# A change to a kernel

A Trainium2 kernel in Tile for eight cores. Each change is traced through the code before it is run; then its result is given, and at the end why.

## The inputs

From the reference program:

~~~python
kernel_name = 'mk_xattn_ffn_d1_seqx_r4_626ebd'
~~~

The reference program's inputs, by name, type and shape, before any split over the cores:

~~~text
x: bfloat16 [2, 512, 512]
ctx_512: bfloat16 [2, 1024, 128]
L0_xattn_Wq: bfloat16 [2048, 512]
L0_xattn_w_kc_q: bfloat16 [16, 128, 384]
L0_xattn_w_kc_kv: bfloat16 [16, 128, 128]
L0_xattn_W_qr: bfloat16 [16, 384, 64]
L0_xattn_W_kr: bfloat16 [16, 128, 64]
L0_xattn_Wo: bfloat16 [512, 2048]
L0_ffn_gate_w: bfloat16 [2048, 512]
L0_ffn_gate_b: bfloat16 [2048]
L0_ffn_val_w: bfloat16 [2048, 512]
L0_ffn_val_b: bfloat16 [2048]
L0_ffn_out_w: bfloat16 [512, 2048]
L0_ffn_out_b: bfloat16 [512]
~~~

## The kernel

This version passes the check below.

~~~python
import ml_dtypes
import numpy as np
import concourse.bass as bass
import concourse.tile as tile
from concourse import mybir
from concourse.libnrt import PhysicalAddress, logical_to_physical_core_id
from concourse.kernels.custom_comms.operand import get_peer_info
BF = mybir.dt.bfloat16
F8 = mybir.dt.float8e4
F32 = mybir.dt.float32
OP = mybir.AluOpType
AF = mybir.ActivationFunctionType
AX = mybir.AxisListType
ET = mybir.EngineType
HS = ("core_b", "hbm")
ALL = ("core_a", "core_b", "hbm")
ZLO = 1e-20
ZHI = 1e30
GE = (ET.PE, ET.DVE, ET.Activation, ET.Pool, ET.SP)
MAGIC = 12582912.0
GROUP = [list(range(8))]
def input_shard_spec():
    return {
        "x": ("core_a", None, None),
        "ctx_512": ("core_a", None, None),
        "L0_xattn_Wq": (HS, None),
        "L0_xattn_w_kc_q": (HS, None, None),
        "L0_xattn_w_kc_kv": (HS, None, None),
        "L0_xattn_W_qr": (HS, None, None),
        "L0_xattn_W_kr": (HS, None, None),
        "L0_xattn_Wo": (None, HS),
        "L0_ffn_gate_w": (ALL, None),
        "L0_ffn_val_w": (ALL, None),
        "L0_ffn_out_w": (None, ALL),
    }
def _q_tables():
    inv = (1.0 / 10000.0 ** (np.arange(0, 384, 2, dtype=np.float32) / np.float32(384))).astype(np.float32)
    f = np.arange(512, dtype=np.float32)[:, None] * inv[None, :]
    sin = np.repeat(np.sin(f), 2, axis=-1).T
    cos = np.repeat(np.cos(f), 2, axis=-1).T
    sp = np.concatenate([sin[192:], -sin[:192]], axis=0)
    t = np.stack([cos.reshape(3, 128, 512), sp.reshape(3, 128, 512)])
    return np.ascontiguousarray(t.transpose(2, 1, 0, 3)).astype(ml_dtypes.bfloat16)
def _kv_tables():
    inv = (1.0 / 10000.0 ** (np.arange(0, 128, 2, dtype=np.float32) / np.float32(128))).astype(np.float32)
    f = np.arange(1024, dtype=np.float32)[:, None] * inv[None, :]
    sin = np.repeat(np.sin(f), 2, axis=-1)
    cos = np.repeat(np.cos(f), 2, axis=-1)
    sg = np.concatenate([-sin[:, :64], sin[:, 64:]], axis=1)
    t = np.stack([cos, sg]).reshape(2, 128, 8, 128)
    return np.ascontiguousarray(t.transpose(1, 0, 2, 3)).astype(ml_dtypes.bfloat16)
def _route(arm, r):
    lg = arm.logical - arm.logical % 8 + r
    pa = PhysicalAddress.from_phys(logical_to_physical_core_id(lg, arm.node_id_4), node_id=arm.node_id_4)
    return get_peer_info(arm.pa, pa)
def _some_engines(mask, n, start):
    bits = [i for i in range(16) if mask >> i & 1]
    return sum(1 << bits[(start + k) % len(bits)] for k in range(n))
def kernel(tc: tile.TileContext, ins: dict, outs: list) -> None:
    nc = tc.nc
    V, A, T, G, SP = nc.vector, nc.scalar, nc.tensor, nc.gpsimd, nc.sync
    out = outs[0]
    qtab_d = nc.inline_tensor(_q_tables(), name="qtab")
    kvtab_d = nc.inline_tensor(_kv_tables(), name="kvtab")
    ident_d = nc.inline_tensor(np.eye(128).astype(ml_dtypes.bfloat16), name="identc")
    with (
        tc.tile_pool(name="w", bufs=1) as W,
        tc.tile_pool(name="work", bufs=2) as K,
        tc.tile_pool(name="ptp", bufs=4) as PTP,
        tc.tile_pool(name="ps_s", bufs=3, space=bass.MemoryType.PSUM) as PS,
        tc.tile_pool(name="ps_a", bufs=1, space=bass.MemoryType.PSUM) as PA,
        tc.tile_pool(name="ps_c", bufs=3, space=bass.MemoryType.PSUM) as PC,
        tc.manual_schedule(engines={ET.PE, ET.DVE, ET.Activation, ET.SP, ET.Pool}),
    ):
        xt = W.tile([128, 4, 512], BF, name="xt", tag="e6")
        xr = ins["x"][0, :, :].rearrange("(t p) d -> p t d", p=128)
        ident = W.tile([128, 128], BF, name="ident")
        wq = W.tile([128, 4, 512], BF, name="wq", tag="e7")
        wqs = ins["L0_xattn_Wq"][:, :].rearrange("(h p) d -> p h d", p=128)
        wqr = W.tile([128, 4, 3, 64], BF, name="wqr")
        wkr = W.tile([128, 4, 64], BF, name="wkr")
        wkcq = W.tile([128, 4, 384], BF, name="wkcq", tag="e9")
        wkcqs = ins["L0_xattn_w_kc_q"][:, :, :].rearrange("h k q -> k h q")
        ctx = W.tile([128, 8, 128], BF, name="ctx")
        kvtab = W.tile([128, 2, 8, 128], BF, name="kvtab_s", tag="e8")
        qtab = W.tile([128, 3, 2, 512], BF, name="qtab_s", tag="e1")
        SP.dma_start(out=xt[:, 0, :], in_=xr[:, 0, :])
        A.dma_start(out=xt[:, 1, :], in_=xr[:, 1, :])
        SP.dma_start(out=wq[:, 0, :], in_=wqs[:, 0, :])
        A.dma_start(out=ident[:], in_=ident_d[:])
        SP.dma_start(out=xt[:, 2, :], in_=xr[:, 2, :])
        A.dma_start(out=xt[:, 3, :], in_=xr[:, 3, :])
        SP.dma_start(out=ctx[:], in_=ins["ctx_512"][0, :, :].rearrange("(p b) d -> p b d", p=128))
        SP.dma_start(out=wqr[:], in_=ins["L0_xattn_W_qr"][:, :, :].rearrange("h (p c) r -> p h c r", c=3))
        SP.dma_start(out=wkr[:], in_=ins["L0_xattn_W_kr"][:, :, :].rearrange("h d r -> d h r"))
        SP.dma_start(out=kvtab[:], in_=kvtab_d[:])
        SP.dma_start(out=wkcq[:, 0, :], in_=wkcqs[:, 0, :])
        for c in range(3):
            SP.dma_start(out=qtab[:, c, :, :], in_=qtab_d[:, c, :, :])
        SP.dma_start(out=wq[:, 1:4, :], in_=wqs[:, 1:4, :])
        SP.dma_start(out=wkcq[:, 1:4, :], in_=wkcqs[:, 1:4, :])
        wgv = W.tile([128, 2, 2, 512], BF, name="wgv", tag="e2")
        for i, n in enumerate(("L0_ffn_gate_w", "L0_ffn_val_w")):
            SP.dma_start(out=wgv[:, i, :, :], in_=ins[n][:, :].rearrange("(j p) d -> p j d", p=128))
        wout = W.tile([128, 4, 256], BF, name="wout")
        SP.dma_start(out=wout[:], in_=ins["L0_ffn_out_w"][:, :].rearrange("(o p) h -> p o h", p=128))
        wkv = W.tile([128, 4, 128], BF, name="wkv")
        SP.dma_start(out=wkv[:], in_=ins["L0_xattn_w_kc_kv"][:, :, :].rearrange("h k d -> k h d"))
        wo = W.tile([128, 4, 512], BF, name="wo")
        SP.dma_start(out=wo[:], in_=ins["L0_xattn_Wo"][:, :].rearrange("(o p) h -> p o h", p=128))
        pid = SP.partition_id()
        grp = SP.snap(pid % 4)
        xown = W.tile([128, 512], BF, name="xown")
        SP.dma_start(out=xown[:], in_=ins["x"][0, bass.ds(grp * 128, 128), :])
        gbr = W.tile([128, 1024], BF, name="gbr")
        vb = W.tile([128, 1024], BF, name="vb")
        vbr = W.tile([128, 1024], BF, name="vbr")
        ob = W.tile([128, 512], BF, name="ob")
        SP.dma_start(out=ob[:], in_=ins["L0_ffn_out_b"][:].unsqueeze(0).partition_broadcast(128))
        SP.dma_start(out=gbr[:], in_=ins["L0_ffn_gate_b"][1024:2048].unsqueeze(0).partition_broadcast(128))
        SP.dma_start(out=vbr[:], in_=ins["L0_ffn_val_b"][1024:2048].unsqueeze(0).partition_broadcast(128))
        SP.dma_start(out=vb[:], in_=ins["L0_ffn_val_b"][0:1024].unsqueeze(0).partition_broadcast(128))
        negh = W.tile([128, 4], F32, name="negh")
        V.memset(negh[:], -0.5)
        onesf = W.tile([128, 128], F32, name="onesf")
        V.memset(onesf[:], 1.0)
        c128 = W.tile([128, 1], F32, name="c128")
        V.memset(c128[:], 128.0 / 127.0)
        wz = W.tile([128, 512], BF, name="wz")
        V.memset(wz[:], 0.0)
        kvr = W.tile([128, 8, 136], BF, name="kvr")
        G.memset(kvr[:, :, 128:129], 1.0)
        dum = W.tile([128, 1], F32, name="dum")
        A.activation(out=dum[:], in_=negh[:, 0:1], func=AF.Exp)
        def psc(dt=F32):
            return PC.tile([128, 512] if dt == F32 else [128, 1024], dt, tag="c", name="psc")
        def warm(n, m=512, pool=None):
            if pool is None:
                wp = PA.tile([128, 512], F32, tag="av", name="wp")
            else:
                wp = PS.tile([128, 512], F32, tag="sc", name="wp")
            for _ in range(n):
                T.matmul(wp[:, 0:m], lhsT=wz[:, 0:128], rhs=wz[:, 0:m], start=True, stop=True)
        def a4(ap, a=4):
            return ap.rearrange("p (a b) -> p a b", a=a)
        def ecopy(eng, dst, srct):
            if eng is A:
                A.copy(out=dst, in_=srct)
            else:
                V.tensor_copy(out=dst, in_=srct)
        wqc = W.tile([128, 4, 512], BF, name="wqc", tag="e5")
        wqT = W.tile([128, 4, 512], BF, name="wqT")
        wqrT = W.tile([128, 2, 448], BF, name="wqrT")
        wkrT = W.tile([128, 2, 128], BF, name="wkrT")
        wfold = W.tile([128, 4, 6, 128], BF, name="wfold")
        woT = W.tile([128, 4, 512], BF, name="woT")
        vo = W.tile([128, 2052], BF, name="vo")
        wom = W.tile([128, 4], F32, name="wom")
        wob = W.tile([128, 4], BF, name="wob")
        starts = [0, 128, 256, 192, 320, 64]
        def wq_tr(h, eng=None):
            pt = psc(BF)
            for d in range(4):
                T.transpose(pt[:, d * 128 : (d + 1) * 128], wqc[:, h, d * 128 : (d + 1) * 128], ident[:])
            if eng is V:
                V.tensor_copy(out=wqT[:, :, h * 128 : (h + 1) * 128], in_=a4(pt[:, 0:512]))
            else:
                A.copy(out=wqT[:, :, h * 128 : (h + 1) * 128], in_=a4(pt[:, 0:512]))
        def rope_tr(p, eng):
            pt = psc(BF)
            for c in range(3):
                for j in range(2):
                    T.transpose(
                        pt[64 * j : 64 * j + 64, c * 128 : (c + 1) * 128], wqr[:, 2 * p + j, c, :], ident[:]
                    )
            T.transpose(
                pt[:, 384:512], wkr[:, 2 * p : 2 * p + 2, :].rearrange("p h r -> p (h r)"), ident[:]
            )
            ecopy(eng, wqrT[:, p, 0:384].rearrange("p (a c) -> p c a", c=3), a4(pt[:, 0:384], 3))
            ecopy(eng, wkrT[:, p, :], pt[:, 384:512])
            V.tensor_copy(out=wqrT[:, p, 384:448], in_=wqrT[:, p, 0:64])
        def fold(h, eng):
            lo = 64 * (h % 2)
            for part in range(2):
                pf = psc()
                for c in range(3):
                    s0 = starts[part * 3 + c]
                    T.matmul(
                        pf[:, c * 128 : (c + 1) * 128],
                        lhsT=wqrT[lo : lo + 64, h // 2, s0 : s0 + 128],
                        rhs=wkrT[lo : lo + 64, h // 2, :], start=True, stop=True,
                    )
                dst = wfold[:, h, part * 3 : part * 3 + 3, :]
                if eng is A:
                    A.copy(out=dst, in_=a4(pf[:, 0:384], 3))
                else:
                    V.tensor_copy(out=dst, in_=a4(pf[:, 0:384], 3))
        def vo_tr(h):
            pt = psc(BF)
            for o in range(4):
                T.transpose(pt[:, o * 128 : (o + 1) * 128], wo[:, o, h * 128 : (h + 1) * 128], ident[:])
            hs = slice(h, h + 1)
            A.activation(out=woT[:, h, :], in_=pt[:, 0:512], func=AF.Identity, accum_out=wom[:, hs])
            V.tensor_scalar(out=wob[:, hs], in0=wom[:, hs], scalar1=1.0 / 512, scalar2=None, op0=OP.mult)
            V.tensor_scalar(out=wom[:, hs], in0=wom[:, hs], scalar1=-1.0 / 512, scalar2=None, op0=OP.mult)
            V.tensor_scalar(out=woT[:, h, :], in0=woT[:, h, :], scalar1=wom[:, hs], scalar2=None, op0=OP.add)
        def vo_mm(h, eng):
            pf = psc()
            T.matmul(pf[:], lhsT=wkv[:, h, :], rhs=woT[:, h, :], start=True, stop=True)
            ecopy(eng, vo[:, h * 512 : (h + 1) * 512], pf[:])
        def vo_mean():
            pf = PS.tile([128, 512], F32, tag="sc", name="pvm")
            for h in range(4):
                T.matmul(pf[:, h : h + 1], lhsT=wkv[:, h, :], rhs=wob[:, h : h + 1], start=True, stop=True)
            V.tensor_copy(out=vo[:, 2048:2052], in_=pf[:, 0:4])
        mvx = W.tile([128, 2], F32, name="mvx")
        ones2 = W.tile([128, 256], BF, name="ones2")
        nmT = W.tile([128, 128], BF, name="nmT")
        nm2 = W.tile([128, 2], BF, name="nm2")
        def x_stat():
            st = K.tile([128, 6], F32, name="st")
            V.bn_stats(out=st[:], in_=xown[:])
            V.bn_aggr(out=mvx[:], in_=st[:])
            V.tensor_scalar(out=nm2[:, 0:1], in0=mvx[:, 0:1], scalar1=-1.0, scalar2=None, op0=OP.mult)
            V.scalar_tensor_tensor(
                out=nm2[:, 1:2], in0=mvx[:, 0:1], scalar=-1.0, in1=nm2[:, 0:1], op0=OP.mult, op1=OP.subtract
            )
        def fall_zero():
            for f in range(2):
                G.memset(fall[f][:], 0.0)
        def x_row():
            pn = psc(BF)
            T.transpose(pn[0:2, 0:128], nm2[:], ident[:])
            V.tensor_copy(out=nmT[0:2, :], in_=pn[0:2, 0:128])
        lnT = W.tile([128, 4, 512], BF, name="lnT", tag="f1")
        qpT = W.tile([128, 4, 512], BF, name="qpT")
        st_q = {}
        def qhk(h):
            pq = psc()
            for d in range(4):
                T.matmul(
                    pq[:], lhsT=wqT[:, d, h * 128 : (h + 1) * 128], rhs=lnT[:, d, :], start=d == 0, stop=d == 3
                )
            qT = K.tile([128, 512], BF, name="qT")
            A.copy(out=qT[:], in_=pq[:])
            st_q["qT"] = qT
            st_q["u"] = K.tile([128, 3, 2, 512], BF, name="u")
        def qbig(h, c):
            pb = psc()
            T.matmul(pb[:], lhsT=wkcq[:, h, c * 128 : (c + 1) * 128], rhs=st_q["qT"][:], start=True, stop=True)
            qb = K.tile([128, 512], BF, name="qb", tag="qT" if c == 2 else "qb")
            A.copy(out=qb[:], in_=pb[:])
            for k in range(2):
                V.tensor_tensor(out=st_q["u"][:, c, k, :], in0=qb[:], in1=qtab[:, c, k, :], op=OP.mult)
        def qrot(h, cs):
            if 0 in cs:
                st_q["pq2"] = psc()
            pq2 = st_q["pq2"]
            for c in cs:
                for k in range(2):
                    T.matmul(
                        pq2[:], lhsT=wfold[:, h, k * 3 + c, :], rhs=st_q["u"][:, c, k, :],
                        start=k + c == 0, stop=k + c == 3,
                    )
            if 2 in cs:
                V.tensor_tensor(out=qpT[:, h, :], in0=pq2[:], in1=rbc[:], op=OP.mult)
        mv = W.tile([128, 4, 2], F32, name="mv")
        ve = W.tile([128, 4], F32, name="ve")
        rstd = W.tile([128, 4], F32, name="rstd")
        rbc = W.tile([128, 512], F32, name="rbc")
        def ln_stats(t):
            st = K.tile([128, 6], F32, name="st")
            V.bn_stats(out=st[:], in_=xt[:, t, :])
            V.bn_aggr(out=mv[:, t, :], in_=st[:])
        def ln_rstd():
            V.tensor_scalar(out=ve[:], in0=mv[:, :, 1], scalar1=1e-5, scalar2=None, op0=OP.add)
            G.tensor_tensor(out=rstd[:], in0=ve[:], in1=negh[:], op=OP.pow)
        rhl = W.tile([128, 2, 4], BF, name="rhl")
        def ln_split():
            V.tensor_copy(out=rhl[:, 0, :], in_=rstd[:])
            V.tensor_tensor(out=rhl[:, 1, :], in0=rstd[:], in1=rhl[:, 0, :], op=OP.subtract)
        def ln_bcast():
            pr = st_q["pr"] = PA.tile([128, 512], F32, tag="av", name="pr")
            for t in range(4):
                for k in range(2):
                    T.matmul(
                        pr[:, t * 128 : (t + 1) * 128], lhsT=rhl[:, k, t : t + 1].broadcast_to([128, 128]),
                        rhs=ident[:], start=k == 0, stop=k == 1,
                    )
        def x_tr(t):
            pt = psc(BF)
            for d in range(4):
                T.transpose(pt[:, d * 128 : (d + 1) * 128], xt[:, t, d * 128 : (d + 1) * 128], ident[:])
            A.copy(out=lnT[:, :, t * 128 : (t + 1) * 128], in_=a4(pt[:, 0:512]))
        pq0 = PS.tile([128, 512], F32, tag="sc", name="pq0")
        def qhk0(t):
            for d in range(4):
                T.matmul(
                    pq0[:, t * 128 : (t + 1) * 128], lhsT=wqT[:, d, 0:128], rhs=lnT[:, d, t * 128 : (t + 1) * 128],
                    start=d == 0, stop=d == 3,
                )
        ln_stats(0)
        ln_stats(1)
        stw = K.tile([128, 6], F32, name="st")
        mvw = W.tile([128, 2], F32, name="mvw")
        V.bn_stats(out=stw[:], in_=wq[:, 0, :])
        V.bn_aggr(out=mvw[:], in_=stw[:])
        V.tensor_scalar(out=wqc[:, 0, :], in0=wq[:, 0, :], scalar1=mvw[:, 0:1], scalar2=None, op0=OP.subtract)
        ln_stats(2)
        ln_stats(3)
        ln_rstd()
        kt = W.tile([128, 8, 128], BF, name="kt")
        kc = W.tile([128, 8, 128], BF, name="kc")
        G.tensor_tensor(out=kt[:, :, 0:64], in0=ctx[:, :, 64:128], in1=kvtab[:, 1, :, 0:64], op=OP.mult)
        fall = [W.tile([128, 8, 256], BF, name="fall%d" % f) for f in range(2)]
        warm(6)
        x_tr(0)
        x_tr(1)
        warm(1)
        x_tr(2)
        wq_tr(0)
        x_tr(3)
        warm(1)
        for t in range(4):
            qhk0(t)
        st_q["qT"] = K.tile([128, 512], BF, name="qT")
        st_q["u"] = K.tile([128, 3, 2, 512], BF, name="u")
        A.copy(out=st_q["qT"][:], in_=pq0[:])
        V.tensor_tensor(out=kt[:, :, 64:128], in0=ctx[:, :, 0:64], in1=kvtab[:, 1, :, 64:128], op=OP.mult)
        V.tensor_tensor(out=kc[:], in0=ctx[:], in1=kvtab[:, 0, :, :], op=OP.mult)
        ln_split()
        rope_tr(0, A)
        warm(1)
        V.tensor_tensor(out=kvr[:, :, 0:128], in0=kc[:], in1=kt[:], op=OP.add)
        kvrT = W.tile([128, 1024], BF, name="kvrT")
        qbig(0, 0)
        qbig(0, 1)
        qbig(0, 2)
        ln_bcast()
        fold(0, A)
        pk = PS.tile([128, 1024], BF, tag="sc", name="pk")
        for b in range(8):
            T.transpose(pk[:, b * 128 : (b + 1) * 128], kvr[:, b, 0:128], ident[:])
        A.copy(out=kvrT[:, 0:512], in_=pk[:, 0:512])
        A.copy(out=rbc[:], in_=st_q["pr"][:])
        mvh = W.tile([128, 4, 2], F32, name="mvh")
        def wq_mean(h):
            st = K.tile([128, 6], F32, name="st")
            V.bn_stats(out=st[:], in_=wq[:, h, :])
            V.bn_aggr(out=mvh[:, h, :], in_=st[:])
        def wq_sub(h, eng):
            eng.tensor_scalar(out=wqc[:, h, :], in0=wq[:, h, :], scalar1=mvh[:, h, 0:1], scalar2=None, op0=OP.subtract)
        def wq_center(h, eng):
            wq_mean(h)
            wq_sub(h, eng)
        wq_mean(1)
        qrot(0, (0, 1))
        qrot(0, (2,))
        wq_sub(1, V)
        A.copy(out=kvrT[:, 512:1024], in_=pk[:, 512:1024])
        rope_tr(1, A)
        wq_center(2, G)
        hlT = W.tile([128, 256], BF, name="hlT")
        G.memset(ones2[:], 1.0)
        G.memset(nmT[:], 0.0)
        G.memset(hlT[:], 0.0)
        wsrc = (wgv[:, 0, :, :], wgv[:, 1, :, :], wout[:, :, :])
        asum = W.tile([128, 3], F32, name="asum")
        hp = W.tile([128, 3], F32, name="hp")
        hn = W.tile([128, 3], F32, name="hn")
        gsc = W.tile([128, 3], F32, name="gsc")
        wgvT = W.tile([128, 2, 4, 256], BF, name="wgvT")
        woutT = W.tile([128, 2, 512], BF, name="woutT")
        wgvA = [W.tile([128, 8, 4, 256], BF, name="wgvA%d" % i) for i in range(2)]
        woutA = W.tile([128, 8, 2, 512], BF, name="woutA")
        def gam_sum(i, eng):
            if eng is A:
                junk = K.tile([128, 1024], BF, name="junk", tag="ka")
                A.activation(
                    out=junk[:], in_=wsrc[i].rearrange("p a b -> p (a b)"), func=AF.Abs,
                    accum_out=asum[:, i : i + 1],
                )
                return
            V.tensor_reduce(
                out=asum[:, i : i + 1], in_=wsrc[i].rearrange("p a b -> p (a b)"), axis=AX.X, op=OP.add,
                apply_absolute_value=True,
            )
        gall = W.tile([16, 8, 3], F32, name="gall")
        def gam_send():
            pg = psc()
            T.matmul(pg[0:16, 0:3], lhsT=onesf[:, 0:16], rhs=asum[:], start=True, stop=True)
            gs = W.tile([16, 3], F32, name="gs")
            V.tensor_copy(out=gs[:], in_=pg[0:16, 0:3])
            with tc.collective(replica_groups=GROUP, shared_outs=[gall[:]], sems=1) as cc:
                inc = cc.remote_dma_broadcast_einops(
                    gall[:], gs[:], remote_sem=cc.sems[0], repeat="R p f -> S p R f"
                )
                cc.wait_inc(cc.sems[0], inc, acquire=[gall[:]])
        def gam_get():
            pg2 = psc()
            T.matmul(
                pg2[:, 0:24], lhsT=onesf[0:16, :], rhs=gall[:].rearrange("p a b -> p (a b)"), start=True, stop=True
            )
            gam = W.tile([128, 3], F32, name="gam")
            V.tensor_reduce(out=gam[:], in_=pg2[:, 0:24].rearrange("p (r f) -> p f r", f=3), axis=AX.X, op=OP.add)
            V.tensor_scalar(
                out=gam[:], in0=gam[:], scalar1=1.0 / (16 * 2048 * 512), scalar2=1e-5, op0=OP.mult, op1=OP.max
            )
            V.tensor_scalar(out=hp[:], in0=gam[:], scalar1=0.5, scalar2=None, op0=OP.mult)
            V.tensor_scalar(out=hn[:], in0=gam[:], scalar1=-0.5, scalar2=None, op0=OP.mult)
            V.tensor_scalar(out=gsc[:], in0=gam[:], scalar1=1.0 / 127.0, scalar2=None, op0=OP.mult)
        st_w = {}
        def tern_q(i):
            sf = wsrc[i].rearrange("p a b -> p (a b)")
            lo = K.tile([128, 1024], BF, name="tlo", tag="ka")
            hi = K.tile([128, 1024], BF, name="thi", tag="kc")
            qw = K.tile([128, 1024], BF, name="qw", tag="kb")
            V.tensor_scalar(out=lo[:], in0=sf, scalar1=hn[:, i : i + 1], scalar2=None, op0=OP.is_lt)
            V.tensor_scalar(out=hi[:], in0=sf, scalar1=hp[:, i : i + 1], scalar2=None, op0=OP.is_gt)
            V.tensor_tensor(out=qw[:], in0=hi[:], in1=lo[:], op=OP.subtract)
            st_w[i] = qw
        def tern_t(i, eng):
            qw = st_w[i]
            pt = psc(BF) if i < 2 else PA.tile([128, 1024], BF, tag="av", name="pt2")
            if i < 2:
                for d in range(4):
                    for j in range(2):
                        T.transpose(
                            pt[:, d * 256 + j * 128 : d * 256 + (j + 1) * 128],
                            qw[:, j * 512 + d * 128 : j * 512 + (d + 1) * 128], ident[:],
                        )
                ecopy(eng, wgvT[:, i, :, :].rearrange("p a b -> p (a b)"), pt[:])
            else:
                for j in range(2):
                    for o in range(4):
                        T.transpose(
                            pt[:, j * 512 + o * 128 : j * 512 + (o + 1) * 128],
                            qw[:, o * 256 + j * 128 : o * 256 + (j + 1) * 128], ident[:],
                        )
                st_w["pt2"] = pt
        def tern_e2(j):
            A.copy(out=woutT[:, j, :], in_=st_w["pt2"][:, 512 * j : 512 * j + 512])
        ctxA = W.tile([128, 4, 3, 128], BF, name="ctxA")
        ctxB = W.tile([128, 512], BF, name="ctxB")
        zA = W.tile([128, 3, 4], F32, name="zA")
        st_a = {}
        def S(h, lb):
            sc = PS.tile([128, 512], F32, tag="sc", name="sc")
            T.matmul(sc[:], lhsT=kvrT[:, lb * 128 : (lb + 1) * 128], rhs=qpT[:, h, :], start=True, stop=True)
            pe = PTP.tile([128, 512], BF, name="pe")
            A.activation(out=pe[:], in_=sc[:], func=AF.Exp)
            st_a[lb] = pe
        def AV(h, lb):
            if lb == 0:
                st_a["av"] = PA.tile([128, 4, 256], F32, tag="av", name="av")
            av = st_a["av"]
            for sb in range(4):
                T.matmul(
                    av[:, sb, 0:129], lhsT=st_a[lb][:, sb * 128 : (sb + 1) * 128], rhs=kvr[:, lb, 0:129],
                    start=lb == 0 and sb % 2 == 0, stop=lb == 7 and sb % 2 == 1,
                )
        def norm(h):
            av = st_a["av"]
            rz = K.tile([128, 4], F32, name="rz")
            V.reciprocal(out=rz[:], in_=av[:, :, 128])
            if h == 3:
                guard(av[:, :, 128], 4, "b")
            cn = K.tile([128, 4, 128], BF, name="cn")
            for f in range(2) if h == 3 else [slice(0, 4)]:
                fs = slice(2 * f, 2 * f + 2) if h == 3 else f
                n = 2 if h == 3 else 4
                V.tensor_tensor(
                    out=cn[:, fs, :], in0=av[:, fs, 0:128],
                    in1=rz[:, fs].unsqueeze(2).broadcast_to([128, n, 128]), op=OP.mult,
                )
            if h < 3:
                V.tensor_copy(out=zA[:, h, :], in_=av[:, :, 128])
            st_a["cn"] = cn
        def cn_tr(h):
            pt = psc(BF)
            for sb in range(4):
                T.transpose(pt[:, sb * 128 : (sb + 1) * 128], st_a["cn"][:, sb, :], ident[:])
            V.tensor_copy(out=ctxA[:, :, h, :], in_=a4(pt[:, 0:512]))
        def run(fs):
            for f in fs:
                f[0](*f[1:])
        rcA = W.tile([128, 4, 3, 128], BF, name="rcA")
        rcB = W.tile([128, 4, 128], BF, name="rcB")
        voA = []
        st_c = {}
        w0v = wgvA[0][:].rearrange("p r b c -> p r (b c)")
        w1v = wgvA[1][:].rearrange("p r b c -> p r (b c)")
        wov = woutA[:].rearrange("p r a b -> p r (a b)")
        def open_group():
            voA.extend(W.tile([128, 2052], BF, name="voA%d" % g, tag=t) for g, t in enumerate(("e6", "e7", "e5", "e8")))
            st_c["cm"] = tc.collective(
                replica_groups=GROUP, shared_outs=[rcA[:], rcB[:], w0v, w1v, wov] + [v[:] for v in voA], sems=10, stream="p"
            )
            st_c["cc"] = st_c["cm"].__enter__()
        def group_send(i, srcf, dstf, local=False):
            cc = st_c["cc"]
            for arm in tc.SwitchCoreId([ET.Pool], n=128):
                r = arm.logical % 8
                base = r - r % 4
                trs = []
                for j in range(4):
                    if local and j == r % 4:
                        continue
                    pi = _route(arm, base + j)
                    n = 5 if local else 4
                    trs.append(
                        bass.RemoteDMATransfer(
                            dma_engine_mask=_some_engines(pi.peer_dma_mask, n, n * ((j - r - 1) % 4)),
                            srcs=[srcf(j)],
                            dsts=[bass.Dst(dstf(r % 4), rid=pi.peer_routing_id, pnc=pi.peer_pid,
                                           write_sem=cc.sems[i].sem)],
                        )
                    )
                cc.remote_dma_fused(trs, local_sem=cc.sems[6 + i])
                if local:
                    G.tensor_copy(out=dstf(r % 4), in_=srcf(r % 4))
        def wcast(i, dst, srct):
            cc = st_c["cc"]
            cc.remote_dma_broadcast_einops(
                dst, srct, remote_sem=cc.sems[3 + i], repeat="R p f -> S p R f",
                local_sem=cc.sems[9] if i == 0 else None,
            )
        def w_send(i):
            wcast(i, (w0v, w1v)[i], wgvT[:, i, :, :].rearrange("p b c -> p (b c)"))
        def vo_send():
            open_group()
            group_send(
                0, lambda j: vo[:], lambda g: voA[g][:], True
            )
        zst = {}
        def guard(z, n, tag):
            c1 = W.tile([128, n], F32, name="zc1" + tag)
            c2 = W.tile([128, n], F32, name="zc2" + tag)
            zcn = W.tile([128, 1], F32, name="zcn" + tag)
            V.tensor_scalar(out=c1[:], in0=z, scalar1=ZLO, scalar2=None, op0=OP.is_ge)
            V.scalar_tensor_tensor(
                out=c2[:], in0=z, scalar=ZHI, in1=c1[:], op0=OP.is_le, op1=OP.mult, accum_out=zcn[:]
            )
            zst[tag] = zcn
        def flag(tag, eng):
            pz = PS.tile([128, 512], F32, tag="sc", name="pz") if tag == "b" else psc()
            T.matmul(pz[0:1, 0:1], lhsT=zst[tag][:], rhs=onesf[:, 0:1], start=True, stop=True)
            zi = W.tile([1, 1], mybir.dt.int32, name="zi" + tag)
            ecopy(eng, zi[:], pz[0:1, 0:1])
            zst[tag] = zi
        def fallback(off, qs, dst, bank):
            bb = bank[:].bitcast(BF)
            m2 = K.tile([128, 2], F32, name="m2")
            nm = K.tile([128, 1], F32, name="nm")
            for f in range(2):
                T.matmul(bank[:], lhsT=qs, rhs=kvrT[:, 512 * f : 512 * f + 512], start=True, stop=True)
                V.tensor_reduce(out=m2[:, f : f + 1], in_=bank[:], axis=AX.X, op=OP.max)
            V.tensor_reduce(out=nm[:], in_=m2[:], axis=AX.X, op=OP.max)
            V.tensor_scalar(out=nm[:], in0=nm[:], scalar1=-1.0, scalar2=None, op0=OP.mult)
            pf = K.tile([128, 1024], BF, name="pf", tag="u")
            for f in range(2):
                T.matmul(bank[:], lhsT=qs, rhs=kvrT[:, 512 * f : 512 * f + 512], start=True, stop=True)
                A.activation(out=pf[:, 512 * f : 512 * f + 512], in_=bank[:], func=AF.Exp, bias=nm[:])
            for lb in range(8):
                T.transpose(bb[:, lb * 128 : (lb + 1) * 128], pf[:, lb * 128 : (lb + 1) * 128], ident[:])
            pfT = K.tile([128, 1024], BF, name="pfT", tag="u")
            V.tensor_copy(out=pfT[:], in_=bb)
            for lb in range(8):
                T.matmul(
                    bank[:, 0:129], lhsT=pfT[:, lb * 128 : (lb + 1) * 128], rhs=kvr[:, lb, 0:129],
                    start=lb == 0, stop=lb == 7,
                )
            rzf = K.tile([128, 1], F32, name="rzf")
            V.reciprocal(out=rzf[:], in_=bank[:, 128:129])
            cnf = K.tile([128, 128], BF, name="cnf")
            V.tensor_scalar(out=cnf[:], in0=bank[:, 0:128], scalar1=rzf[:], scalar2=None, op0=OP.mult)
            T.transpose(bb[:, 0:128], cnf[:], ident[:])
            V.tensor_copy(out=dst, in_=bb[:, 0:128])
        def redo(tag, full, hs):
            good = nc.values_load(zst[tag][0:1, 0:1], engines=GE, min_val=0, max_val=full)
            with tc.If(good < full):
                bank = PS.tile([128, 512], F32, tag="sc", name="fb") if tag == "b" else PC.tile([128, 512], F32, tag="c", name="fb")
                with tc.For_i(0, 4, 1) as it:
                    off = it * 128
                    for h in hs:
                        if h == 3:
                            dst = ctxB[:, bass.ds(off, 128)]
                        else:
                            dst = ctxA[:].rearrange("p a b c -> p (a b c)")[:, bass.ds(it * 384 + h * 128, 128)]
                        fallback(off, qpT[:, h, bass.ds(off, 128)], dst, bank)
        def guard_a():
            guard(zA[:].rearrange("p a b -> p (a b)"), 12, "a")
        def send_a():
            redo("a", 1536, (0, 1, 2))
            group_send(
                1, lambda j: ctxA[:, j, :, :].rearrange("p a b -> p (a b)"),
                lambda g: rcA[:, g, :, :].rearrange("p a b -> p (a b)"),
            )
        xs = []
        def xs_init():
            xs.extend((psc(), psc()))
            for f in range(2):
                T.matmul(xs[f][:, 0:256], lhsT=ident[:], rhs=xown[:, 256 * f : 256 * f + 256], start=True, stop=False)
                T.matmul(xs[f][:, 0:256], lhsT=nmT[:], rhs=ones2[:, 0:256], start=False, stop=False)
        fills = {
            0: {2: [(wq_tr, 1, V), (gam_sum, 0, V), (gam_sum, 1, V)],
                3: [(fold, 1, V)], 8: [(gam_sum, 2, A), (wq_center, 3, G)], 9: [(wq_tr, 2), (gam_send,), (vo_tr, 0), (fall_zero,)]},
            1: {2: [(fold, 2, V)], 3: [(vo_mm, 0, V), (vo_tr, 1)], 4: [(vo_tr, 2)], 5: [(vo_mm, 1, A), (x_stat,)],
                6: [(vo_tr, 3)], 7: [(vo_mm, 2, V), (wq_tr, 3)],
                8: [(x_row,), (vo_mm, 3, V), (vo_mean,), (vo_send,)], 9: [(gam_get,)]},
            2: {2: [(fold, 3, V), (tern_q, 0)], 5: [(tern_t, 0, V), (w_send, 0)]},
            3: {2: [(guard_a,)], 3: [(xs_init,), (flag, "a", V)], 4: [(send_a,), (tern_q, 1)], 6: [(tern_q, 2)], 8: [(tern_t, 1, A)] },
        }
        for h in range(4):
            def fill(k):
                run(fills[h].get(k, []))
            more = h < 3
            for lb in range(3):
                S(h, lb)
            if 0 < h < 3:
                qhk(h + 1)
            if h == 3:
                cn_tr(2)
            fill(2)
            AV(h, 0)
            S(h, 3)
            if h == 0:
                qhk(1)
            fill(3)
            if 0 < h < 3:
                qbig(h + 1, 0)
            AV(h, 1)
            S(h, 4)
            fill(4)
            if more:
                qbig(h + 1, min(h, 1))
            AV(h, 2)
            S(h, 5)
            if 0 < h < 3:
                cn_tr(h - 1)
            fill(5)
            if more:
                qbig(h + 1, 1 + min(h, 1))
            AV(h, 3)
            S(h, 6)
            fill(6)
            if h == 0:
                qbig(1, 2)
            elif more:
                qrot(h + 1, (0,))
            AV(h, 4)
            S(h, 7)
            fill(7)
            if more:
                qrot(h + 1, ((0, 1), (1,), (1, 2))[h])
            AV(h, 5)
            if h < 2:
                qrot(h + 1, (2,))
            fill(8)
            AV(h, 6)
            fill(9)
            AV(h, 7)
            norm(h)
        gbb = W.tile([128, 1024], BF, name="gbb", tag="e9")
        SP.dma_start(out=gbb[:], in_=ins["L0_ffn_gate_b"][0:1024].unsqueeze(0).partition_broadcast(128))
        def xs_mm(g, h, fs=(0, 1)):
            for f in fs:
                T.matmul(
                    xs[f][:, 0:256], lhsT=rcA[:, g, h, :] if h < 3 else rcB[:, g, :],
                    rhs=voA[g][:, h * 512 + 256 * f : h * 512 + 256 * f + 256],
                    start=False, stop=g == 3 and h == 3,
                )
        def xm_mm(g, h):
            T.matmul(
                pmn[:, 0:1], lhsT=rcA[:, g, h, :] if h < 3 else rcB[:, g, :],
                rhs=voA[g][:, 2048 + h : 2049 + h], start=g + h == 0, stop=g == 3 and h == 3,
            )
        cc = st_c["cc"]
        cc.wait_inc(cc.sems[0], 15, acquire=[v[:] for v in voA])
        cc.wait_inc(cc.sems[1], 16, acquire=[rcA[:]])
        order = [(g, h) for g in range(4) for h in range(3)]
        def xs_next(n):
            for _ in range(n):
                xs_mm(*order.pop(0))
        def ctx_tr(f):
            pt = PS.tile([128, 1024], BF, tag="sc", name="pt3")
            for k in range(2):
                T.transpose(pt[:, k * 128 : (k + 1) * 128], st_a["cn"][:, 2 * f + k, :], ident[:])
            ecopy(A, ctxB[:, 256 * f : 256 * f + 256], pt[:, 0:256])
        xs_next(3)
        flag("b", A)
        ctx_tr(0)
        xs_next(1)
        ctx_tr(1)
        redo("b", 512, (3,))
        group_send(2, lambda j: ctxB[:, j * 128 : (j + 1) * 128], lambda g: rcB[:, g, :])
        w_send(1)
        xs_next(8)
        cc.wait_inc(cc.sems[2], 16, acquire=[rcB[:]])
        for f in range(2):
            for g in range(4):
                xs_mm(g, 3, (f,))
        A.activation(out=dum[:], in_=negh[:, 0:1], func=AF.Silu)
        ve2 = W.tile([128, 1], F32, name="ve2")
        rs2 = W.tile([128, 1], F32, name="rs2")
        sqj = K.tile([128, 512], BF, name="sqj", tag="qb")
        v2h = W.tile([128, 2], F32, name="v2h")
        mxh = W.tile([128, 2], F32, name="mxh")
        for f in range(2):
            V.tensor_reduce(
                out=mxh[:, f : f + 1], in_=xs[f][:, 0:256], axis=AX.X, op=OP.max, apply_absolute_value=True
            )
            A.activation(
                out=sqj[:, 256 * f : 256 * f + 256], in_=xs[f][:, 0:256], func=AF.Square, scale=512.0**-0.5,
                accum_out=v2h[:, f : f + 1],
            )
        mx = W.tile([128, 1], F32, name="mx")
        V.tensor_scalar(
            out=mx[:], in0=mxh[:, 0:1], scalar1=mxh[:, 1:2], scalar2=1e-5 * 1e-5**0.5, op0=OP.max, op1=OP.max
        )
        imx = W.tile([128, 1], F32, name="imx")
        V.reciprocal(out=imx[:], in_=mx[:])
        mt = W.tile([128, 1], F32, name="mt")
        tern_t(2, None)
        pmn = PS.tile([128, 512], F32, tag="sc", name="pmn")
        for g in range(4):
            for h in range(4):
                xm_mm(g, h)
        warm(5, pool=PS)
        xq = W.tile([128, 512], BF, name="xq")
        xq1 = W.tile([128, 512], F32, name="xq1", tag="e4")
        xqT = W.tile([128, 4, 128], BF, name="xqT")
        xb = W.tile([128, 512], F32, name="xb", tag="e8")
        sls = [slice(0, 256), slice(256, 512)]
        A.activation(
            out=xq1[:, sls[1]], in_=xs[1][:, 0:256], func=AF.Relu, scale=imx[:], bias=c128[:]
        )
        xps = [slice(0, 128), slice(128, 256)]
        V.tensor_scalar(
            out=xq1[:, sls[0]], in0=xs[0][:, 0:256], scalar1=imx[:], scalar2=127.0, op0=OP.mult, op1=OP.mult
        )
        for sl in xps:
            V.tensor_scalar(
                out=xq1[:, sl], in0=xq1[:, sl], scalar1=127.0, scalar2=MAGIC, op0=OP.min, op1=OP.add
            )
        for sl in xps:
            V.tensor_scalar(
                out=xq[:, sl], in0=xq1[:, sl], scalar1=MAGIC - 128.0, scalar2=MAGIC, op0=OP.max, op1=OP.subtract
            )
        V.tensor_scalar(
            out=xq1[:, sls[1]], in0=xq1[:, sls[1]], scalar1=127.0, scalar2=255.0, op0=OP.mult, op1=OP.min
        )
        for d in range(2):
            ptd = psc(BF) if d == 0 else PS.tile([128, 1024], BF, tag="sc", name="ptd")
            T.transpose(ptd[:, 0:128], xq[:, d * 128 : (d + 1) * 128], ident[:])
            ecopy((V, A)[d], xqT[:, d, :], ptd[:, 0:128])
        V.scalar_tensor_tensor(
            out=ve2[:], in0=v2h[:, 0:1], scalar=1e-5, in1=v2h[:, 1:2], op0=OP.add, op1=OP.add
        )
        G.tensor_tensor(out=rs2[:], in0=ve2[:], in1=negh[:, 0:1], op=OP.pow)
        V.tensor_scalar(
            out=xq[:, sls[1]], in0=xq1[:, sls[1]], scalar1=MAGIC, scalar2=MAGIC + 128.0, op0=OP.add, op1=OP.subtract
        )
        V.tensor_tensor(out=mt[:], in0=pmn[:, 0:1], in1=mvx[:, 0:1], op=OP.add)
        chunks = ((0, 512), (512, 512), (1024, 512), (1536, 256), (1792, 256))
        def wsl(c, i, d):
            c0, w = chunks[c]
            if w == 512:
                return wgvA[i][:, 2 * c : 2 * c + 2, d, :]
            return wgvA[i][:, c0 // 256, d, :]
        gas, vas = {}, {}
        def gate_mm(c, ds=(0, 1, 2, 3)):
            c0, w = chunks[c]
            if 0 in ds:
                gas[c] = PS.tile([128, 512], F32, tag="sc", name="ga")
            for d in ds:
                T.matmul(
                    gas[c][:, 0:w], lhsT=xqT[:, d, :], rhs=wsl(c, 0, d), start=d == 0, stop=d == 3 and c < 2
                )
            if c >= 2:
                T.matmul(gas[c][:, 0:w], lhsT=hlT[:, 0:128], rhs=gbr[:, c0 - 1024 : c0 - 1024 + w], start=False, stop=True)
        cc.wait_inc(cc.sems[3], 16, acquire=[w0v])
        gate_mm(0, (0,))
        gate_mm(1, (0,))
        ptx = PS.tile([128, 1024], BF, tag="sc", name="ptx")
        for d in range(2):
            T.transpose(ptx[:, d * 128 : (d + 1) * 128], xq[:, 256 + d * 128 : 256 + (d + 1) * 128], ident[:])
        V.tensor_copy(out=xqT[:, 2:4, :].rearrange("p a b -> p (a b)"), in_=ptx[:, 0:256])
        gate_mm(0, (1,))
        gate_mm(1, (1,))
        tern_e2(0)
        tern_e2(1)
        wcast(2, wov, woutT[:].rearrange("p a b -> p (a b)"))
        gx = W.tile([128, 1], F32, name="gx")
        V.tensor_scalar(out=gx[:], in0=mx[:], scalar1=rs2[:], scalar2=1e-5, op0=OP.mult, op1=OP.max)
        sgv = W.tile([128, 2], F32, name="sgv")
        V.tensor_scalar(out=sgv[:], in0=gsc[:, 0:2], scalar1=gx[:], scalar2=None, op0=OP.mult)
        hm = W.tile([128, 4], F32, name="hm")
        V.memset(hm[:, 3:4], 1e-5)
        hf = W.tile([128, 2049], F32, name="hh", tag="e1")
        x3 = W.tile([128, 512], F32, name="x3", tag="e4")
        for f in range(2):
            A.activation(out=x3[:, sls[f]], in_=xs[f][:, 0:256], func=AF.Identity, bias=mt[:])
        G.tensor_tensor(out=xb[:], in0=x3[:], in1=ob[:], op=OP.add)
        cc.wait_inc(cc.sems[6], 15, acquire_for_writing=[vo[:]], block_collective=True)
        cc.wait_inc(cc.sems[7], 16, acquire_for_writing=[ctxA[:]], block_collective=True)
        cc.wait_inc(cc.sems[8], 16, acquire_for_writing=[ctxB[:]], block_collective=True)
        cc.wait_inc(
            cc.sems[9], nc.gpsimd.remote_dma_broadcast_local_sem_inc,
            acquire_for_writing=[wgvT[:, 0, :, :].rearrange("p b c -> p (b c)")], block_collective=True,
        )
        cc.wait_inc(cc.sems[4], 16, acquire=[w1v])
        cc.wait_inc(cc.sems[5], 16, acquire=[wov])
        st_c["cm"].__exit__(None, None, None)
        def hmax(c, w=None):
            c0 = chunks[c][0]
            w = w or chunks[c][1]
            V.tensor_reduce(
                out=hm[:, c : c + 1], in_=hf[:, c0 : c0 + w], axis=AX.X, op=OP.max, apply_absolute_value=True
            )
        def bias_row():
            ph = psc(BF)
            for i in range(2):
                T.transpose(ph[0:2, 128 * i : 128 * i + 128], hl[:, i, :], ident[:])
            A.copy(out=hlT[0:2, :], in_=ph[0:2, 0:256])
        def val_mm(c):
            c0, w = chunks[c]
            vas[c] = psc()
            for d in range(4):
                T.matmul(vas[c][:, 0:w], lhsT=xqT[:, d, :], rhs=wsl(c, 1, d), start=d == 0, stop=d == 3 and c < 2)
            if c >= 2:
                T.matmul(
                    vas[c][:, 0:w], lhsT=hlT[:, 128:256], rhs=vbr[:, c0 - 1024 : c0 - 1024 + w], start=False, stop=True
                )
        g2s, v1s = {}, {}
        def gate_ev(c):
            c0, w = chunks[c]
            cs = slice(c0, c0 + w)
            g2s[c] = K.tile([128, 512], F32, name="g2", tag="kb")
            if c < 2:
                g1 = K.tile([128, 512], F32, name="g1", tag="ka")
                V.scalar_tensor_tensor(
                    out=g1[:], in0=gas[c][:], scalar=sgv[:, 0:1], in1=gbb[:, cs], op0=OP.mult, op1=OP.add
                )
                A.activation(out=g2s[c][:], in_=g1[:], func=AF.Silu)
            else:
                A.activation(out=g2s[c][:, 0:w], in_=gas[c][:, 0:w], func=AF.Silu, scale=sgv[:, 0:1])
        def val_ev(c):
            c0, w = chunks[c]
            cs = slice(c0, c0 + w)
            v1s[c] = K.tile([128, 512], F32, name="v1", tag="kc")
            V.scalar_tensor_tensor(
                out=v1s[c][:, 0:w], in0=vas[c][:, 0:w], scalar=sgv[:, 1:2], in1=vb[:, cs], op0=OP.mult, op1=OP.add
            )
        def hprod(c):
            c0, w = chunks[c]
            if c < 2:
                V.tensor_tensor(out=hf[:, c0 : c0 + w], in0=g2s[c][:, 0:w], in1=v1s[c][:, 0:w], op=OP.mult)
            else:
                V.scalar_tensor_tensor(
                    out=hf[:, c0 : c0 + w], in0=vas[c][:, 0:w], scalar=sgv[:, 1:2], in1=g2s[c][:, 0:w],
                    op0=OP.mult, op1=OP.mult,
                )
        gate_mm(0, (2, 3))
        gate_mm(1, (2, 3))
        gate_ev(0)
        gate_ev(1)
        isg = W.tile([128, 2], F32, name="isg")
        V.reciprocal(out=isg[:], in_=sgv[:])
        hl = W.tile([128, 2, 2], BF, name="hl")
        V.tensor_copy(out=hl[:, :, 0], in_=isg[:])
        V.tensor_tensor(out=hl[:, :, 1], in0=isg[:], in1=hl[:, :, 0], op=OP.subtract)
        val_mm(0)
        val_mm(1)
        val_ev(0)
        bias_row()
        hprod(0)
        gate_mm(2)
        val_ev(1)
        hprod(1)
        gate_ev(2)
        hmax(0)
        val_mm(2)
        hmax(1)
        gate_mm(3)
        gate_ev(3)
        val_mm(3)
        hprod(2)
        gate_mm(4)
        gate_ev(4)
        hprod(3)
        val_mm(4)
        hmax(2)
        V.tensor_reduce(out=hf[:, 2048:2049], in_=hm[:, 0:4], axis=AX.X, op=OP.max)
        hprod(4)
        mh = W.tile([128, 1], F32, name="mh")
        V.tensor_reduce(out=mh[:], in_=hf[:, 1536:2049], axis=AX.X, op=OP.max, apply_absolute_value=True)
        imh = W.tile([128, 1], F32, name="imh")
        V.reciprocal(out=imh[:], in_=mh[:])
        warm(9)
        hqT = W.tile([128, 16, 128], BF, name="hqT", tag="f1")
        po = [PA.tile([128, 512], F32, tag="av", name="po2a"), PS.tile([128, 512], F32, tag="sc", name="po2b")]
        q1 = [K.tile([128, 512], F32, name="q1", tag=("ka", "kb", "kb", "kc")[c]) for c in range(4)]
        hq = [K.tile([128, 512], BF, name="hq", tag=("qT", "qT", "qb", "qb")[c]) for c in range(4)]
        pieces = ((0, 128), (128, 128), (256, 256), (512, 256), (768, 256), (1024, 256), (1280, 256), (1536, 512))
        def q_at(i, tiles):
            c0, w = pieces[i]
            return tiles[c0 // 512][:, c0 % 512 : c0 % 512 + w]
        def q_h(i):
            c0, w = pieces[i]
            return hf[:, c0 : c0 + w]
        def q_r(i):
            A.activation(out=q_at(i, q1), in_=q_h(i), func=AF.Relu, scale=imh[:], bias=c128[:])
        def q_d(i, step, eng=V):
            if step == 0:
                eng.tensor_scalar(out=q_at(i, q1), in0=q_h(i), scalar1=imh[:], scalar2=127.0, op0=OP.mult, op1=OP.mult)
            elif step == 1:
                eng.tensor_scalar(
                    out=q_at(i, q1), in0=q_at(i, q1), scalar1=127.0, scalar2=MAGIC, op0=OP.min, op1=OP.add
                )
            else:
                eng.tensor_scalar(
                    out=q_at(i, hq), in0=q_at(i, q1), scalar1=MAGIC - 128.0, scalar2=MAGIC, op0=OP.max, op1=OP.subtract
                )
        def q_v1(i):
            V.tensor_scalar(out=q_at(i, q1), in0=q_at(i, q1), scalar1=127.0, scalar2=255.0, op0=OP.mult, op1=OP.min)
        def q_v2(i):
            V.tensor_scalar(
                out=q_at(i, hq), in0=q_at(i, q1), scalar1=MAGIC, scalar2=MAGIC + 128.0, op0=OP.add, op1=OP.subtract
            )
        pts = {}
        def q_t(i):
            src = q_at(i, hq)
            if i == 7:
                pts[i] = [psc(BF), psc(BF)]
                for j in range(4):
                    T.transpose(pts[i][j // 2][:, (j % 2) * 128 : (j % 2 + 1) * 128], src[:, j * 128 : (j + 1) * 128], ident[:])
                return
            pts[i] = psc(BF)
            for j in range(pieces[i][1] // 128):
                T.transpose(pts[i][:, j * 128 : (j + 1) * 128], src[:, j * 128 : (j + 1) * 128], ident[:])
        def q_e(i, eng):
            c0, w = pieces[i]
            if eng is None:
                for f, e in ((0, A), (1, V)):
                    k0 = c0 // 128 + 2 * f
                    ecopy(e, hqT[:, k0 : k0 + 2, :].rearrange("p a b -> p (a b)"), pts[i][f][:, 0:256])
                return
            ecopy(
                eng, hqT[:, c0 // 128 : (c0 + w) // 128, :].rearrange("p a b -> p (a b)"), pts[i][:, 0:w]
            )
        def q_mm(f, *ks):
            for k in ks:
                T.matmul(
                    po[f][:, 0:256], lhsT=hqT[:, k, :], rhs=woutA[:, k // 2, k % 2, 256 * f : 256 * f + 256],
                    start=k == 0, stop=k == 15,
                )
        q_d(7, 0, G)
        q_d(7, 1, G)
        for i in (2, 3, 4, 5):
            q_r(i)
        for step in range(3):
            q_d(0, step)
            q_d(1, step)
        q_t(0)
        q_t(1)
        q_v1(2)
        q_e(0, V)
        q_v2(2)
        q_e(1, V)
        q_mm(0, 0)
        q_t(2)
        q_mm(1, 0)
        q_e(2, A)
        q_r(6)
        q_v1(3)
        q_v1(4)
        q_v2(3)
        q_v2(4)
        q_mm(0, 1)
        q_mm(1, 1)
        q_t(3)
        q_v1(5)
        q_e(3, V)
        q_v2(5)
        q_v1(6)
        q_mm(0, 2, 3)
        q_mm(1, 2)
        q_t(4)
        q_e(4, A)
        q_mm(1, 3)
        q_mm(0, 4, 5)
        q_t(5)
        q_v2(6)
        q_d(7, 2)
        q_e(5, A)
        q_mm(0, 6, 7)
        q_t(6)
        q_e(6, A)
        q_mm(1, 4)
        q_t(7)
        q_e(7, None)
        q_mm(0, 8, 9, 10, 11, 12, 13, 14, 15)
        q_mm(1, 5, 6, 7, 8, 9, 10, 11, 12, 13, 14, 15)
        so = W.tile([128, 1], F32, name="so")
        V.tensor_scalar(out=so[:], in0=mh[:], scalar1=gsc[:, 2:3], scalar2=None, op0=OP.mult)
        fin = W.tile([128, 2, 256], BF, name="fin")
        oview = out[:, :, :].rearrange("b (g p) d -> p (b g) d", p=128)
        for f in range(2):
            V.scalar_tensor_tensor(
                out=fin[:, f, :], in0=po[f][:, 0:256], scalar=so[:], in1=xb[:, 256 * f : 256 * f + 256],
                op0=OP.mult, op1=OP.add,
            )
        with tc.collective(
            replica_groups=GROUP, shared_outs=[fall[0][:], fall[1][:]], sems=2, stream="f"
        ) as cc:
            for arm in tc.SwitchCoreId([ET.Pool], n=128):
                r = arm.logical % 8
                pi = _route(arm, 0)
                for f in range(2):
                    cc.remote_dma(
                        fall[f][:, r, :], fin[:, f, :], remote_sem=cc.sems[f], pid=pi.peer_pid,
                        routing_id=pi.peer_routing_id,
                        dma_engine_mask=_some_engines(pi.peer_dma_mask, 8, 0),
                    )
                if r == 0:
                    for f in range(2):
                        cc.wait_inc(cc.sems[f], 64, acquire=[fall[f][:]])
        for f in range(2):
            (SP if f == 0 else A).dma_start(out=oview[:, :, 256 * f : 256 * f + 256], in_=fall[f][:])
~~~

## The check

Each version is built for the chip and then run in the instruction-level simulator with its race detector on. The run must end, and the outputs must be finite and agree with the reference within bounds. A version can fail by a data race, a semaphore race, a deadlock, NaN or inf, wrong values, a read of memory that it has not written, or a refusal by the build. The simulator fills memory that was never written with NaN and refuses most reads of bytes that still belong to an earlier tile. Tile gives a tile its slot at its first write; tiles of one tag take their slots in the order in which the code first writes them, while other ready work may be reordered; a deadlock over slots is found when the kernel is built.

## Change 1, to the kernel above

~~~diff
--- before.py
+++ after.py
@@ -795,8 +795,8 @@
         V.tensor_scalar(out=gx[:], in0=mx[:], scalar1=rs2[:], scalar2=1e-5, op0=OP.mult, op1=OP.max)
         sgv = W.tile([128, 2], F32, name="sgv")
         V.tensor_scalar(out=sgv[:], in0=gsc[:, 0:2], scalar1=gx[:], scalar2=None, op0=OP.mult)
-        hm = W.tile([128, 4], F32, name="hm")
-        V.memset(hm[:, 3:4], 1e-5)
+        hm = W.tile([128, 5], F32, name="hm")
+        V.memset(hm[:, 4:5], 1e-5)
         hf = W.tile([128, 2049], F32, name="hh", tag="e1")
         x3 = W.tile([128, 512], F32, name="x3", tag="e4")
         for f in range(2):
@@ -891,10 +891,10 @@
         hprod(3)
         val_mm(4)
         hmax(2)
-        V.tensor_reduce(out=hf[:, 2048:2049], in_=hm[:, 0:4], axis=AX.X, op=OP.max)
         hprod(4)
+        V.tensor_reduce(out=hf[:, 2048:2049], in_=hm[:], axis=AX.X, op=OP.max)
         mh = W.tile([128, 1], F32, name="mh")
-        V.tensor_reduce(out=mh[:], in_=hf[:, 1536:2049], axis=AX.X, op=OP.max, apply_absolute_value=True)
+        V.tensor_reduce(out=mh[:], in_=hf[:, 1792:2049], axis=AX.X, op=OP.max, apply_absolute_value=True)
         imh = W.tile([128, 1], F32, name="imh")
         V.reciprocal(out=imh[:], in_=mh[:])
         warm(9)
~~~

### Trace

1. The diff, hunk by hunk.
 - Hunk 1: `hm` grows from [128, 4] to [128, 5] F32 in pool `w` (bufs=1, own tag "hm"). The memset of 1e-5 moves from column 3 to column 4.
 - Hunk 2a: the reduce of `hm` into `hf[:, 2048:2049]` moves from before `hprod(4)` to after it, and reads `hm[:]`, columns 0 to 4.
 - Hunk 2b: the reduce into `mh` reads `hf[:, 1792:2049]` (257 columns) where it read `hf[:, 1536:2049]` (513 columns).

2. Which columns of `hm` are written? The writers are `V.memset(hm[:, 4:5], 1e-5)` and, in `hmax(c)`, `out=hm[:, c : c + 1]`. The calls of `hmax` after `val_mm`/`hprod` are listed by hand: `hmax(0)` follows `gate_ev(2)`; `hmax(1)` follows `val_mm(2)`; `hmax(2)` follows `val_mm(4)`. Is there an `hmax(3)`? The context of the second hunk runs `hprod(3)`, `val_mm(4)`, `hmax(2)`, then `hprod(4)`, then the moved reduce. The diff adds no call, and the definition's only other mention is the `def`. So columns 0, 1, 2 and 4 are written and column 3 is not.

3. Could an earlier line write column 3? The name `hm` is created by `hm = W.tile([128, 5], F32, name="hm")` immediately before the memset, and no whole-tile memset of `hm` exists. The old memset line wrote `hm[:, 3:4]`; it is the line replaced. `hm` has no shared tag, so it gets its own slot and no earlier tile of this tag left data there. Its bytes in column 3 are therefore unwritten.

4. Who reads column 3? `V.tensor_reduce(out=hf[:, 2048:2049], in_=hm[:], axis=AX.X, op=OP.max)` reads all five columns, on all 128 partitions. Column 3 is 4 bytes per partition that the simulator has filled with NaN. The read is unconditional and stands on the straight line of the kernel, so it occurs on every schedule.

5. Is the coverage of `hf` intact otherwise? Chunks: 0 is 0 to 511, 1 is 512 to 1023, 2 is 1024 to 1535, 3 is 1536 to 1791, 4 is 1792 to 2047. In the passing code columns 0 to 2 of `hm` cover 0 to 1535, column 3 is the 1e-5 floor, and the last reduce covers 1536 to 2047 plus the scalar at 2048. In the changed code the last reduce starts at 1792, so chunk 3 (256 columns) must come through `hm[:, 3]`. Nothing puts it there. Even with column 3 holding something harmless, the maximum would miss chunk 3, and `mh` would be too small in rows whose largest magnitude lies there. That would be a second, later fault of values.

6. Is the reorder itself a hazard? `hprod(4)` writes `hf[:, 1792:2048]` and the moved reduce writes `hf[:, 2048:2049]`: disjoint bytes, both on Vector. The final reduce reads 1792 to 2048 inclusive after both. The Trainium skill's Vector page warns that a same-engine read after write needs a semaphore; the kernel's accesses are tracked tile by tile and Tile emits the waits, so this closes.

7. Are the operands legal and does the space fit? `hm` grows by 4 bytes per partition, too small to matter. A max reduce over [128, 5] and one over [128, 257], both F32 in SBUF on Vector with a [128, 1] output, have the same form as before. No semaphore, tag or PSUM bank changes.

8. How would the fault be met first? Two forms are candidates: a report of a read of unwritten memory, or NaN on the way. Tile gives `hm` its slot at its first write, the memset of column 4, so the tile is allocated and owned when the reduce reads it; the read is in bounds and of its own bytes, not of a released tile. The refusal that the check describes concerns bytes that still belong to an earlier tile, while memory never written is filled with NaN. The category for a read of memory never written names this cause directly; NaN turning up is its consequence: the reduce would take NaN from column 3 into `hf[:, 2048:2049]`, then `mh`, `imh` and every row, unless the max drops NaN, in which case step 5 leaves wrong values.

9. Weighing. The certain fault is the unconditional read of `hm[:, 3:4]`, which no line writes; the missing chunk 3 in the maximum ranks behind it. No race, semaphore or slot fault was found. The forecast is a failure by a read of memory that was never written, with NaN as the next likeliest label and wrong values third.

Verdict before the run: it reads memory that it has not written, or goes out of bounds (chance of passing: 3 in 100).

### Result

The version read memory that it had not written, or went out of bounds.

~~~text
concourse.bass_interp.WorkerFailure: Worker process crashed during simulation: 1 (exit code 1), 2 (exit code 1), 3 (exit code 1), 4 (exit code 1), 5 (exit code 1), 6 (exit code 1), 7 (exit code 1), 8 (exit code 1)
Worker 1 raised RuntimeError: Attempt to read data for sbuf tensor hm_1850 (id: 205) accessed memory that's partially uninitialized
(The other workers' errors are in this exception's `raised`, and on stderr.)
~~~

## Trying a fix

Steps 2 to 4 found this fault: the message's `hm_1850` is `hm`, partially uninitialized because column 3 has no writer. The repair can supply chunk 3's maximum there; `hmax(3)` after `hprod(3)` does so before the moved reduce.

~~~diff
--- before.py
+++ after.py
@@ -892,4 +892,5 @@
         val_mm(4)
         hmax(2)
+        hmax(3)
         hprod(4)
         V.tensor_reduce(out=hf[:, 2048:2049], in_=hm[:], axis=AX.X, op=OP.max)
~~~

`hmax(3)` reads columns 1536 to 1791, already written by `hprod(3)`, and fills `hm[:, 3:4]`. The five columns then cover 0 to 1535, chunk 3 and the floor, and the last reduce adds 1792 to 2048. No tile, semaphore or tag is added, and the access is ordered like the other three. A hidden second fault is the only remaining doubt, and none was found. Chance of passing: 96 in 100.

The patched version passed the check.

The run confirms that `hmax(3)` supplies the missing column and that no second fault stops the check; the patched version was not run on a chip. The patch cures the fault and covers chunk 3 again. It keeps the whole change and gives up nothing of it, at the price of one more Vector reduce. Directly after `hprod(3)`, before `hmax(2)`, is another place for the call.

## Why change 1 failed

The deciding rule, that a Vector reduce may cover only bytes some line has written, comes from the check and the message. In the original kernel the memset wrote the last column of a four-column tile, and the final reduce began at 1536, so chunk 3 needed no column of its own.

A chip would be harmed too (not run). Whatever stale value the unwritten column held would enter the maximum, and chunk 3 would be left out of `mh` whatever that value was, so the quantization scale of a row could be too large or too small.

The trace in hindsight. The forecast was right, and steps 2 to 4 decided it. Step 8 put the unwritten read ahead of NaN as the first report; the result settles it as the read. The second fault, chunk 3 missing from the maximum in step 5, was never reached by the run; the patched version does not have it, because `hmax(3)` covers 1536 to 1791. Step 6 rests on Tile emitting the wait between the Vector instructions, and the patched version, which keeps the reorder, passed.

To carry over. When a change widens a tile of partial maxima, moves its constant slot and shortens the final reduce, list the writer of every column that the widened read covers, and check that each chunk dropped from the final reduce has its own partial maximum.
